# A change to a kernel

A Trainium2 kernel in Tile. Each change is traced through the code before it is run; then its result is given, and at the end why.

## The inputs

From the reference program:

~~~python
kernel_name = 'mk_adj_resnorm_d1_adj_512_9267eb'
def setup_inputs(seed: int = 0):
    np.random.seed(seed)
    _w = jnp.asarray
    def _rec_inputs():
        import jax
        import jax.numpy as jnp
        _gk = jax.random.key(seed)
        x = -0.0002928 + 1 * jax.random.normal(jax.random.fold_in(_gk, 1), (16, 1024, 512), jnp.float32)
        _w = (1.0 + jnp.arange(1024, dtype=jnp.float32)) ** -0.5
        _w = _w / _w.mean()
        _pij = jnp.clip(0.00390625 * _w[:, None] * _w[None, :], 0.0, 1.0)
        _a = jax.random.uniform(jax.random.fold_in(_gk, 2), (1024, 1024)) < _pij
        _af = _a.astype(jnp.float32)
        adj = _af
        return x, adj
    x, adj = _rec_inputs()
    def _L0_gnn_setup():
        import jax, jax.numpy as jnp
        import numpy as np
        B, N, D, H = (4, 2048, 512, 8)
        HD = D // H
        key = jax.random.key(seed)
        ks = jax.random.split(key, 10)
        x = jax.random.normal(ks[0], (B, N, D), dtype=jnp.float32)
        adj = (jax.random.uniform(ks[1], (N, N)) < 0.1).astype(jnp.float32)
        s = 1.0 / np.sqrt(D)
        Wq = jax.random.normal(ks[2], (D, D), dtype=jnp.float32) * s
        Wk = jax.random.normal(ks[3], (D, D), dtype=jnp.float32) * s
        Wv = jax.random.normal(ks[4], (D, D), dtype=jnp.float32) * s
        Wo = jax.random.normal(ks[5], (D, D), dtype=jnp.float32) * s
        bq = jnp.zeros((D,), jnp.float32)
        bk = jnp.zeros((D,), jnp.float32)
        bv = jnp.zeros((D,), jnp.float32)
        bo = jnp.zeros((D,), jnp.float32)
        return {'x': x, 'adj': adj, 'Wq': Wq, 'bq': bq, 'Wk': Wk, 'bk': bk, 'Wv': Wv, 'bv': bv, 'Wo': Wo, 'bo': bo}
    _L0_gnn_all = _L0_gnn_setup()
    _L0_gnn_in = {k: v for k, v in _L0_gnn_all.items() if k in ('Wq', 'bq', 'Wk', 'bk', 'Wv', 'bv', 'Wo', 'bo', )}
    del _L0_gnn_all
    return {
        "x": x,
        "adj": adj,
        "L0_gnn_Wq": _L0_gnn_in["Wq"],
        "L0_gnn_bq": _L0_gnn_in["bq"],
        "L0_gnn_Wk": _L0_gnn_in["Wk"],
        "L0_gnn_bk": _L0_gnn_in["bk"],
        "L0_gnn_Wv": _L0_gnn_in["Wv"],
        "L0_gnn_bv": _L0_gnn_in["bv"],
        "L0_gnn_Wo": _L0_gnn_in["Wo"],
        "L0_gnn_bo": _L0_gnn_in["bo"],
    }
~~~

## The kernel

This version passes the check below. Parts that the changes do not touch are left out, as marked.

~~~python
from contextlib import ExitStack
import concourse.bass as bass
import concourse.tile as tile
from concourse import mybir
from concourse.bass import ds, ts
from concourse.bass_types import dram_disjoint_views
from concourse.masks import make_identity
from concourse._compat import with_exitstack
F32 = mybir.dt.float32
BF16 = mybir.dt.bfloat16
I32 = mybir.dt.int32
AF = mybir.ActivationFunctionType
OP = mybir.AluOpType
AX = mybir.AxisListType
HEADS = 8
EPS = 1e-5
NEG = 1e9
LIMIT = 31.0
RANGE = 1e-25, 1e25
OWN = (2, 1, 2, 3, 4, 5, 5, 7)
BLOCKS = (0, 0, 0, 0, 0, 0, 1, 5)
DEGREE = (8, 8, 8, 8, 8, 8, 16, 80)
AHEAD = 8
KG_BUFS, Q_BUFS, QT_BUFS, PV_BUFS, Y_BUFS = 8, 5, 3, 5, 6
NO_ROW = 65536.0
LONE, ONE_KEY, ONE_KEY_AT = 64, 1, (7, 4)
LAZY = 2
SPILL = range(102, 112)
AHEAD_LAST = 11
ROWS = 3
EARLY = 13
FIRST = 11
LEAD_IN = 39
FRONT_BY = -14
SEGMENT = 64
TOP = 8
ADJ_AT = {-36: (0,), -35: (1, 2), -34: (3, 4), -33: (5,), -32: (6, 7)}
CHECKS_AT = -27
BIAS_AT = -8
REST_FROM = {7: -24, 6: -9}
PRODUCT = 0.86
SUM = 0.87
TRANSPOSE = 0.44
LEAD_SHARE = 3.3
START_SHARE = 2.0
LAST_SHARE = 3.0
P = 128
def tile_general(tc, ident, W, wk, wv, bias_qk, bo_bc, x, adj, out):
    nc = tc.nc
    B, N, D = x.shape
    HD = D // HEADS
    NPAIR = D // P
    NT = N // P
    HALF = N // 2
    scale = 1.0 / HD ** 0.5
    with tc.tile_pool(name="gwork", bufs=1) as work, tc.tile_pool(name="gsmall", bufs=2) as small, \
            tc.tile_pool(name="gpsum", bufs=1, space=bass.MemoryType.PSUM) as psum:
        W = dict(W)
        for name, w in (("k", wk), ("v", wv)):
            W[name] = work.tile([P, NPAIR, D], F32, name=f"g_w{name}")
            nc.sync.dma_start(W[name], w.rearrange("(c p) e -> p c e", p=P))
        neg_half = work.tile([P, 1], F32, name="g_neg_half")
        nc.gpsimd.memset(neg_half, -0.5)
        with tc.For_i(0, B, 1) as b:
            xs = work.tile([P, NT, D], F32, name="g_x")
            nc.sync.dma_start(xs, x[ds(b, 1), :, :].rearrange("o (t p) d -> p (o t) d", p=P))
            xT = work.tile([P, NPAIR, N], F32, name="g_xT")
            for c in range(NPAIR):
                p = psum.tile([P, 2, HALF], F32, tag="g_big", name=f"g_pxT_{c}", bufs=3)
                for t in range(NT):
                    nc.tensor.transpose(p[:, t // 4, ts(t % 4, P)], xs[:, t, ts(c, P)], ident)
                nc.vector.tensor_copy(xT[:, c, :], p.rearrange("p a n -> p (a n)"))
            v = work.tile([P, NT, D], F32, name="g_v")
            for t in range(NT):
                p = psum.tile([P, 2, HALF], F32, tag="g_big", name=f"g_pv_{t}", bufs=3)
                for c in range(NPAIR):
                    nc.tensor.matmul(p[:, 0, :], xT[:, c, ts(t, P)], W["v"][:, c, :], start=(c == 0), stop=(c == NPAIR - 1))
                nc.scalar.copy(v[:, t, :], p[:, 0, :])
            oT = work.tile([P, NPAIR, N], F32, name="g_oT")
            for hp in range(NPAIR):
                qk = []
                for i, name in enumerate("qk"):
                    p = psum.tile([P, 2, HALF], F32, tag="g_big", name=f"g_p{name}_{hp}", bufs=3)
                    for c in range(NPAIR):
                        for n in range(2):
                            nc.tensor.matmul(
                                p[:, n, :], W[name][:, c, ts(hp, P)], xT[:, c, ts(n, HALF)],
                                start=(c == 0), stop=(c == NPAIR - 1),
                            )
                    s = work.tile([P, N], F32, tag=f"g_{name}T", name=f"g_{name}T_{hp}")
                    k = i * NPAIR + hp
                    nc.vector.tensor_scalar(
                        s, p.rearrange("p a n -> p (a n)"), bias_qk[:, k:k + 1], scale if i == 0 else 1.0,
                        op0=OP.add, op1=OP.mult,
                    )
                    qk.append(s)
                q, k = qk
                for qt in range(NT):
                    m = work.tile([P, N], F32, tag="g_m", name=f"g_m_{hp}_{qt}", bufs=2)
                    nc.sync.dma_start(m, adj[ds(qt * P, P), :])
                    nc.gpsimd.tensor_scalar(m, m, -1.0, NEG, op0=OP.add, op1=OP.mult)
                    av = psum.tile([P, P], F32, tag="g_av", name=f"g_av_{hp}_{qt}")
                    for h in range(2):
                        sc = psum.tile([P, 2, HALF], F32, tag="g_big", name=f"g_sc_{hp}_{qt}_{h}", bufs=3)
                        for n in range(2):
                            nc.tensor.matmul(
                                sc[:, n, :], q[ts(h, HD), ts(qt, P)], k[ts(h, HD), ts(n, HALF)], start=True, stop=True
                            )
                        e = work.tile([P, N], F32, tag="g_e", name=f"g_e_{hp}_{qt}_{h}", bufs=2)
                        st = small.tile([P, 3], F32, name="g_st")
# ... lines 111 to 117 left out
                        pt = psum.tile([P, 2, HALF], F32, tag="g_big", name=f"g_pt_{hp}_{qt}_{h}", bufs=3)
                        for t in range(NT):
                            nc.tensor.transpose(pt[:, t // 4, ts(t % 4, P)], e[:, ts(t, P)], ident)
                        eT = work.tile([P, NT, P], F32, tag="g_eT", name=f"g_eT_{hp}_{qt}_{h}", bufs=2)
# ... lines 122 to 128 left out
            for t in range(NT):
                p = psum.tile([P, 2, HALF], F32, tag="g_big", name=f"g_po_{t}", bufs=3)
# ... lines 131 to 135 left out
                stats = small.tile([P, nc.vector.BN_STATS_DIM], F32, name="g_stats")
                mv = small.tile([P, nc.vector.BN_AGGR_DIM], F32, name="g_mv")
                nc.vector.bn_stats(stats, y)
                nc.vector.bn_aggr(mv, stats)
                rstd = small.tile([P, 1], F32, name="g_rstd")
# ... lines 141 to 159 left out
):
    nc = tc.nc
    B, N, D = x.shape
    HD = D // HEADS
    NPAIR = D // P
    NT = N // P
    HALF = N // 2
# ... lines 167 to 169 left out
    NS = sum(BLOCKS)
    NB = NS + sum(OWN)
    first = [sum(BLOCKS[:t]) for t in range(NT)]
    SHORT = [t for t in range(NT) if not BLOCKS[t]]
    SHORT_KEYS = max(OWN[t] for t in SHORT)
# ... lines 175 to 177 left out
        own.append(own[-1] + (OWN[t - 1] if t > len(SHORT) else SHORT_KEYS))
    NK = own[-1] + OWN[-1]
    NBT = NB - OWN[ONE_KEY]
    assert OWN[ONE_KEY] == 1 and BLOCKS[ONE_KEY] == 0
    const = ctx.enter_context(tc.tile_pool(name="const", bufs=1))
    ident = const.tile([P, P], F32, name="ident")
    make_identity(nc, ident)
    W = {}
    for name in "qo":
        W[name] = const.tile([P, NPAIR, D], F32, name=f"w{name}")
    bias_qk = const.tile([P, 2 * NPAIR], F32, name="bias_qk")
    bo_bc = const.tile([P, D], F32, name="bo_bc")
    flag = const.tile([1, 1], I32, name="flag")
    def broadcast(t, v):
        nc.scalar.dma_start(t, bass.AP(tensor=v.tensor, offset=v.offset, ap=[[0, P], [1, D]]))
    def load_w(t, w):
        nc.scalar.dma_start(t, w.rearrange("(c p) e -> p c e", p=P))
    with ExitStack() as main:
        one = main.enter_context(tc.tile_pool(name="one", bufs=1))
        work = main.enter_context(tc.tile_pool(name="work", bufs=1))
        small = main.enter_context(tc.tile_pool(name="small", bufs=4))
        psum = main.enter_context(tc.tile_pool(name="psum", bufs=1, space=bass.MemoryType.PSUM))
        dram = main.enter_context(tc.tile_pool(name="dram", bufs=1, space=bass.MemoryType.DRAM))
        def fill_psum(name):
            return psum.tile([P, HALF], F32, tag="fill", name=name, bufs=4)
        neg_half = one.tile([P, 1], F32, name="neg_half")
        nc.gpsimd.memset(neg_half, -0.5)
        neg_one = one.tile([P, 1], F32, name="neg_one")
        nc.gpsimd.memset(neg_one, -1.0)
        mean = one.tile([P, 1], F32, name="mean")
        nc.gpsimd.memset(mean, 1.0 / N)
        SPAN = N
        place = one.tile([P, SPAN], F32, name="place")
        nc.gpsimd.iota(place, pattern=[[1, SPAN]], base=1, channel_multiplier=0, allow_small_or_imprecise_dtypes=True)
        placed = one.tile([P, max(BLOCKS)], F32, name="placed")
        nc.gpsimd.iota(placed, pattern=[[P, max(BLOCKS)]], base=1, channel_multiplier=1, allow_small_or_imprecise_dtypes=True)
        query = one.tile([P, NT], F32, name="query")
        nc.gpsimd.iota(query, pattern=[[P, NT]], base=0, channel_multiplier=1, allow_small_or_imprecise_dtypes=True)
        before = one.tile([P, P], F32, name="before")
        bq_bc = one.tile([P, D], F32, name="bq_bc")
        bk_norm = one.tile([P, 1], F32, name="bk_norm")
        B11, B21, B22, T1, T2, T3, T4 = (
            work.tile([P, 2, D], F32, tag=name, name=name, bufs=1) for name in ("b11", "b21", "b22", "t1", "t2", "t3", "t4")
        )
        B12 = [None]
        sums = one.tile([P, NS, P], F32, name="sums")
        key_row = one.tile([P, NS + NK], I32, name="key_row")
        query_row, query_row0 = (one.tile([P, NS], I32, name=name) for name in ("query_row", "query_row0"))
        absent = one.tile([P, NK], F32, name="absent")
        check = one.tile([P, 2 * NT + 2], F32, name="check")
        lone = one.tile([P, 1], F32, name="lone")
        lone_norm = one.tile([P, B], F32, name="lone_norm")
        ends = one.tile([P, 2, B], F32, name="ends")
        asked, ranked = (one.tile([P, NT, 2 + TOP], F32, name=name) for name in ("asked", "ranked"))
        key, rank = (one.tile([P, NT], F32, name=name) for name in ("key", "rank"))
        rank_row, asked_row = (one.tile([P, NT], I32, name=name) for name in ("rank_row", "asked_row"))
        ADJ = []
        gmax = one.tile([P, B], F32, name="gmax")
        kv_rows = [dram.tile([N + 1, 2 * D], F32, name=f"kv_rows_{i}") for i in range(ROWS)]
        q_rows = [dram.tile([N, D], F32, name=f"q_rows_{i}") for i in range(ROWS)]
        order = dram.tile([N, 2 + TOP], F32, name="order")
        kv_views = [dram_disjoint_views(rows, NT) for rows in kv_rows]
        order_views = dram_disjoint_views(order, NT)
        out_views = dram_disjoint_views(out, B * NT)
        x_rows = x.rearrange("b n d -> (b n) d")
        spill = [dram.tile([P, D], F32, name=f"spill_{i}") for i in range(len(SPILL))]
        residual = [dram.tile([P, D], F32, name=f"residual_{i}") for i in range(B * NT - SPILL[0])]
        zeros = work.tile([P, D + HEADS], F32, tag="pv0", name="zeros", bufs=3)
        nc.gpsimd.memset(zeros, 0.0)
        bias_rows = work.tile([2 * NPAIR, D + HEADS], F32, tag="pv0", name="bias_rows", bufs=3)[:, 0:P]
        bv_rows = work.tile([NPAIR, D + HEADS], F32, tag="pv0", name="bv_rows", bufs=3)[:, 0:P]
        def loads():
            load_w(W["q"], wq)
            broadcast(bq_bc, bq)
            nc.vector.tensor_scalar(bq_bc, bq_bc, scale, None, op0=OP.mult)
            yield
            B12[0] = work.tile([P, 2, D], F32, tag="kv", name="b12", bufs=5)
            load_w(B11, wk[0:HD2, :])
            load_w(B21, wk[HD2:D, :])
            load_w(B12[0], wv[0:HD2, :])
            load_w(B22, wv[HD2:D, :])
            for _ in range(5):
                yield
            load_w(W["o"], wo)
            for i in range(ROWS):
                nc.scalar.dma_start(kv_rows[i][N:N + 1, 0:D], zeros[0:1, 0:D])
                if i:
                    nc.scalar.dma_start(q_rows[i][ds(ONE_KEY * P, P), :], zeros[:, 0:D])
            nc.vector.tensor_scalar(before, place[:, 0:P], -1.0, query[:, 0:1], op0=OP.add, op1=OP.is_gt)
            yield
            nc.vector.tensor_tensor(T1, B12[0], B11, op=OP.subtract)
            nc.vector.tensor_tensor(T2, B22, T1, op=OP.subtract)
            combined.append(True)
            yield
            nc.vector.tensor_tensor(T3, B22, B12[0], op=OP.subtract)
            nc.vector.tensor_tensor(T4, B21, T2, op=OP.subtract)
            yield
            broadcast(bo_bc, bo)
            nc.scalar.dma_start(bias_rows[0:NPAIR, :], bq.rearrange("(c p) -> c p", p=P))
            nc.scalar.dma_start(bias_rows[NPAIR:, :], bk.rearrange("(c p) -> c p", p=P))
            nc.scalar.dma_start(bv_rows, bv.rearrange("(c p) -> c p", p=P))
        def bias_setup():
            bk_bc = work.tile([P, D], F32, tag="y", name="bk_bc", bufs=Y_BUFS)
            broadcast(bk_bc, bk)
            yield
            n4 = small.tile([P, NPAIR], F32, name="bk_norms", bufs=1)
            nc.vector.tensor_tensor(bk_bc, bk_bc, bk_bc, op=OP.mult)
            nc.vector.tensor_reduce(n4, bk_bc.rearrange("p (h d) -> p h d", d=P), axis=AX.X, op=OP.add)
            nc.vector.tensor_reduce(bk_norm, n4, axis=AX.X, op=OP.max)
            yield
            pb = fill_psum("pb")
            nc.tensor.transpose(pb[:, 0:2 * NPAIR], bias_rows, ident[:2 * NPAIR, :2 * NPAIR])
            nc.tensor.transpose(pb[:, 2 * NPAIR:3 * NPAIR], bv_rows, ident[:NPAIR, :NPAIR])
            yield
            nc.vector.tensor_copy(bias_qk, pb[:, 0:2 * NPAIR])
            bv_col = one.tile([P, NPAIR], F32, name="bv_col")
            nc.vector.tensor_copy(bv_col, pb[:, 2 * NPAIR:3 * NPAIR])
            bvb = work.tile([P, NPAIR, P], F32, tag="y", name="bvb", bufs=Y_BUFS)
            nc.vector.tensor_copy(bvb, bv_col[:, :, None].to_broadcast([P, NPAIR, P]))
            yield
            pb = fill_psum("pb3")
            for c in range(NPAIR):
                nc.tensor.matmul(pb, bvb[:, c, :], W["o"][:, c, :], start=(c == 0), stop=(c == NPAIR - 1))
            yield
            nc.vector.tensor_tensor(bo_bc, pb, bo_bc, op=OP.add)
        now, plan, rest, urgent, known, waiting, combined = [0], {}, {}, [], [], [], []
        def later(k, fn):
            plan.setdefault(now[0] + k, []).append(fn)
        def later_last(k, fn):
            rest.setdefault(now[0] + k, []).append(fn)
        def most(t, scratch, copied):
            nc.vector.tensor_tensor(scratch, ADJ[t], place, op=OP.mult)
            nc.vector.max(out=asked[:, t, 2:], in_=scratch)
            nc.scalar.activation(copied, ADJ[t], AF.Copy, accum_out=asked[:, t, 1:2])
        def ranks():
            yield
            for t in range(NT):
                ADJ.append(work.tile([P, N], F32, tag="kvg", name=f"adj_{t}", bufs=KG_BUFS))
                nc.gpsimd.dma_start(ADJ[t], adj[ds(t * P, P), :])
            nc.gpsimd.dma_start(order.rearrange("(p t) c -> p (t c)", p=P), zeros[:, 0:(2 + TOP) * NT])
            nc.vector.tensor_copy(asked[:, :, 0], query)
            keys, row = (work.tile([P, N], F32, tag="kv", name=name, bufs=5) for name in ("keys", "key_of"))
            while now[0] <= max(ADJ_AT):
                for t in ADJ_AT.get(now[0], ()):
                    most(t, keys, row)
                yield
            nc.vector.scalar_tensor_tensor(key, asked[:, :, 1], float(N), query, op0=OP.mult, op1=OP.add)
            nc.vector.tensor_copy(keys.rearrange("p (t q) -> p t q", t=NT), key[:, :, None].to_broadcast([P, NT, P]))
            yield
            pk = [fill_psum(f"pkeys_{i}") for i in range(2)]
            for t in range(NT):
                nc.tensor.matmul(pk[t // 4][:, ts(t % 4, P)], keys[:, ts(t, P)], ident, start=True, stop=True)
            for i in range(2):
                nc.scalar.copy(row[:, ts(i, HALF)], pk[i])
            yield
            def scatter(t):
                nc.gpsimd.indirect_dma_start(
                    out=order_views[t], out_offset=bass.IndirectOffsetOnAxis(ap=rank_row[:, t:t + 1], axis=0),
                    in_=asked[:, t, :], in_offset=None,
                )
            for t in range(NT):
                nc.vector.scalar_tensor_tensor(
                    keys, row, key[:, t:t + 1], place[:, 0:1].to_broadcast([P, N]), op0=OP.is_lt, op1=OP.min, accum_out=rank[:, t:t + 1]
                )
                if t:
                    nc.vector.tensor_copy(rank_row[:, t - 1:t], rank[:, t - 1:t])
                    scatter(t - 1)
                if t % 3 == 2:
                    yield
            nc.vector.tensor_copy(rank_row[:, NT - 1:NT], rank[:, NT - 1:NT])
            scatter(NT - 1)
            yield
            nc.sync.dma_start(ranked[:, 2:, :], order[2 * P:, :].rearrange("(t p) c -> p t c", p=P))
            nc.sync.dma_start(ranked[0:LONE, 0, :], order[0:LONE, :])
            nc.sync.dma_start(ranked[LONE:, 0, :], order[LONE + P:2 * P, :])
            nc.sync.dma_start(ranked[:, ONE_KEY, :], order[LONE:LONE + P, :])
            yield
            yield
            nc.vector.tensor_copy(asked_row, ranked[:, :, 0])
            known.append(True)
            nc.vector.tensor_scalar(lone, ranked[:, 0, 1:2], 0.0, None, op0=OP.is_le)
            nc.vector.tensor_scalar(check[:, 2 * NT:2 * NT + 1], ranked[:, 1, 1:2], 0.0, None, op0=OP.is_le)
            short = len(SHORT)
            off = small.tile([P, NT, 1], F32, name="no_key", bufs=1)
            nc.vector.tensor_scalar(off, ranked[:, :, 2:3], 0.0, N + 1.0, op0=OP.is_le, op1=OP.mult)
            nc.vector.tensor_tensor(ranked[:, :, 2:3], ranked[:, :, 2:3], off, op=OP.add)
            nc.vector.tensor_scalar(ranked[:, :, 2:], ranked[:, :, 2:], -1.0, None, op0=OP.add)
            yield
            for tiles, K in ((slice(0, short), SHORT_KEYS), *((slice(t, t + 1), OWN[t]) for t in range(short, NT))):
                n = tiles.stop - tiles.start
                rows, at = ranked[:, tiles, 2:2 + K], own[tiles.start]
                missing = absent[:, at:at + n * K].rearrange("p (t k) -> p t k", t=n)
                nc.vector.tensor_scalar(missing, rows, 0.0, None, op0=OP.is_lt)
                nc.vector.scalar_tensor_tensor(
                    key_row[:, NS + at:NS + at + n * K].rearrange("p (t k) -> p t k", t=n), missing, NO_ROW, rows,
                    op0=OP.mult, op1=OP.max,
                )
            nc.vector.tensor_scalar(absent, absent, -NEG, None, op0=OP.mult)
            for t in SHORT:
                nc.vector.tensor_scalar(
                    check[:, NT + t:NT + t + 1], ranked[:, t, 1:2], -float(OWN[t]), 0.0, op0=OP.add, op1=OP.max
                )
            listed.update(SHORT)
        def checks():
            for t in range(NT):
                a = ADJ[t]
                nc.scalar.activation(a, a, AF.Square, bias=neg_one, scale=2.0)
                nc.scalar.activation(a, a, AF.Square, bias=neg_one, accum_out=check[:, t:t + 1])
                yield
        listed = set()
        def edges(t):
            nb, J, K = BLOCKS[t], DEGREE[t], OWN[t]
            tag, bufs = ("kvg", KG_BUFS) if J > 16 else ("kv", 5)
            v = work.tile([P, N], F32, tag=tag, name=f"codes_{t}", bufs=bufs)
            nc.gpsimd.indirect_dma_start(
                out=v, out_offset=None, in_=adj, in_offset=bass.IndirectOffsetOnAxis(ap=asked_row[:, t:t + 1], axis=0)
            )
            for _ in range(3):
                yield
            nc.vector.tensor_tensor(v, v, place, op=OP.mult)
            of = v[:, 0:nb * P]
            st = small.tile([P, 4], F32, name="est")
            deg, end, lim, off = (st[:, i:i + 1] for i in range(4))
            kl = small.tile([P, J + 3], F32, tag=f"kl{J}", name=f"kl_{t}", bufs=1)
            yield
            if J > SEGMENT:
                assert J <= N // SEGMENT * 16 <= D
                found = work.tile([P, D], F32, tag="o", name=f"found_{t}", bufs=2)[:, 0:N // SEGMENT * 16]
                for i in range(N // SEGMENT):
                    piece, top = v[:, ts(i, SEGMENT)], found[:, ts(i, 16)]
                    nc.vector.max(out=top[:, 0:8], in_=piece)
                    nc.vector.scalar_tensor_tensor(piece, piece, top[:, 7:8], piece, op0=OP.is_lt, op1=OP.mult)
                    nc.vector.max(out=top[:, 8:16], in_=piece)
                    if i % 4 == 3:
                        yield
                v = found
            for r in range(J // 8):
                nc.vector.max(out=kl[:, ts(r, 8)], in_=v)
                if r < J // 8 - 1:
                    nc.vector.scalar_tensor_tensor(
                        v, v, kl[:, r * 8 + 7:r * 8 + 8], v, op0=OP.is_lt, op1=OP.mult
                    )
                    if J <= SEGMENT or r % 3 == 2:
                        yield
            if J > SEGMENT:
                nc.vector.tensor_scalar(found[:, 0:J], kl[:, 0:J], 0.0, None, op0=OP.is_gt)
                nc.vector.tensor_reduce(st[:, 0:1], found[:, 0:J], axis=AX.X, op=OP.add)
                nc.vector.tensor_tensor(check[:, 2 * NT + 1:], ranked[:, t, 1:2], st[:, 0:1], op=OP.subtract)
            nc.vector.tensor_scalar(deg, ranked[:, t, 1:2], -float(K), 0.0, op0=OP.add, op1=OP.max)
            yield
            po = fill_psum(f"poff_{t}")
            nc.tensor.matmul(po[:, 0:1], before, deg, start=True, stop=True)
            yield
            nc.vector.tensor_copy(off, po[:, 0:1])
            nc.vector.tensor_scalar(kl[:, J:J + 1], po[:, 0:1], -float(K), None, op0=OP.add)
            nc.vector.tensor_copy(kl[:, J + 1:J + 2], ranked[:, t, 0:1])
            nc.vector.tensor_copy(kl[:, J + 2:J + 3], query[:, t:t + 1])
            nc.vector.tensor_tensor(end, off, deg, op=OP.add)
            nc.vector.tensor_scalar(lim, end, -float(nb * P), 0.0, op0=OP.add, op1=OP.max)
            nc.vector.scalar_tensor_tensor(
                check[:, NT + t:NT + t + 1], deg, float(K - J), lim, op0=OP.add, op1=OP.max
            )
            o, span = of, place[:, 0:nb * P]
            nc.vector.tensor_scalar(o, span, off, None, op0=OP.is_gt)
            nc.vector.scalar_tensor_tensor(o, span, end, o, op0=OP.is_le, op1=OP.mult)
            yield
            step = min(nb, HALF // (J + 3))
            assert step * J <= D
            for i0 in range(0, nb, step):
                n = min(step, nb - i0)
                g0 = first[t] + i0
                pg = fill_psum(f"pe_{t}_{i0}")
                g = pg[:, 0:n * (J + 3)].rearrange("p (n j) -> p n j", n=n)
                for i in range(n):
                    nc.tensor.matmul(g[:, i, :], of[:, ts(i0 + i, P)], kl, start=True, stop=True)
                yield
                e = small.tile([P, 2, n], F32, tag=f"ee{n}", name=f"ee_{t}_{i0}", bufs=1)
                m = work.tile([P, D], F32, tag="qk", name=f"em_{t}_{i0}", bufs=2)[:, 0:n * J].rearrange("p (n j) -> p n j", n=n)
                nc.vector.tensor_tensor(e[:, 0, :], placed[:, i0:i0 + n], g[:, :, J], op=OP.subtract)
                nc.vector.tensor_tensor(
                    m, place[:, None, 0:J].to_broadcast([P, n, J]), e[:, 0, :, None].to_broadcast([P, n, J]),
                    op=OP.is_equal,
                )
                nc.vector.tensor_tensor(m, g[:, :, 0:J], m, op=OP.mult)
                nc.vector.tensor_reduce(e[:, 1, :], m, axis=AX.X, op=OP.add)
                nc.vector.tensor_scalar(e[:, 1, :], e[:, 1, :], -1.0, None, op0=OP.add)
                nc.vector.tensor_scalar(e[:, 0, :], e[:, 1, :], 0.0, NO_ROW, op0=OP.is_lt, op1=OP.mult)
                nc.vector.tensor_tensor(key_row[:, g0:g0 + n], e[:, 1, :], e[:, 0, :], op=OP.max)
                nc.vector.tensor_copy(query_row[:, g0:g0 + n], g[:, :, J + 2])
                nc.vector.tensor_copy(query_row0[:, g0:g0 + n], g[:, :, J + 1])
            for i0 in range(0, nb, 4):
                n = min(4, nb - i0)
                pt = fill_psum(f"pof_{t}_{i0}")
                for i in range(n):
                    nc.tensor.transpose(pt[:, ts(i, P)], of[:, ts(i0 + i, P)], ident)
                yield
                nc.scalar.copy(
                    sums[:, first[t] + i0:first[t] + i0 + n, :], pt[:, 0:n * P].rearrange("p (n q) -> p n q", n=n)
                )
            listed.add(t)
        X, XT, SX, KV, VSUM, NRM, Y, OT, PS = {}, {}, {}, {}, {}, {}, {}, {}, {}
        set_up = {}
        def load_x(b, t):
            if b < B:
                if b and not known:
                    waiting.append((b, t))
                    return
                X[b, t] = work.tile([P, D], F32, tag="x", name=f"x_{b}_{t}", bufs=3)
                if b:
                    gather_x(X[b, t], b, t)
                else:
                    nc.sync.dma_start(X[b, t], x[b, ds(t * P, P), :])
        def transpose_x(b, t):
            def pe():
                xs = X.pop((b, t))
                p = fill_psum(f"pxT_{b}_{t}")
                for c in range(NPAIR):
                    nc.tensor.transpose(p[:, ts(c, P)], xs[:, ts(c, P)], ident)
                def out():
                    XT[b, t] = work.tile([P, D], F32, tag="xT", name=f"xT_{b}_{t}", bufs=4)
                    nc.scalar.copy(XT[b, t], p)
                    n = b * NT + t + 3
                    if b * NT + t >= SPILL[0]:
                        nc.sync.dma_start(residual[b * NT + t - SPILL[0]], xs)
                        later(2, lambda: load_x(n // NT, n % NT))
                    else:
                        load_x(n // NT, n % NT)
                    if t % 2 and (b, t) != (0, 1):
                        later(1, combine)
                def combine():
                    s = [work.tile([P, HD2], F32, tag=f"s{i}", name=f"s{i}_{b}_{t}", bufs=1 + i // 4) for i in (1, 2, 3, 4)]
                    x0, x1 = XT[b, t - 1], XT[b, t]
                    nc.vector.tensor_tensor(s[0], x1[:, 0:HD2], x1[:, HD2:D], op=OP.add)
                    nc.vector.tensor_tensor(s[2], x0[:, 0:HD2], x1[:, 0:HD2], op=OP.subtract)
                    nc.vector.tensor_tensor(s[1], s[0], x0[:, 0:HD2], op=OP.subtract)
                    nc.vector.tensor_tensor(s[3], x0[:, HD2:D], s[1], op=OP.subtract)
                    SX[b, t // 2] = s
                later(1, out)
            return [(TRANSPOSE, pe, lambda: (b, t) in X)]
        def product(name, lhs, w, out):
            def unit(c):
                if c == 0:
                    PS[name] = fill_psum(name)
                p = PS[name]
                nc.tensor.matmul(p, lhs(c), w[:, c, :], start=(c == 0), stop=(c == NPAIR - 1))
                if c == NPAIR - 1:
                    del PS[name]
                    later(1, lambda: out(p))
            return [(PRODUCT, lambda c=c: unit(c), None) for c in range(NPAIR)]
        def squares(name, s, sums, scale=1.0):
            for h in range(NPAIR):
                sq = work.tile([P, P], F32, tag="sq", name=f"sq_{name}_{h}", bufs=2)
                nc.scalar.activation(sq, s[:, ts(h, P)], AF.Square, scale=scale, accum_out=sums[:, h:h + 1])
        def norm(b, t, k):
            if b not in NRM:
                NRM[b] = work.tile([P, NT, NPAIR], F32, tag="nrm", name=f"nrm_{b}", bufs=2)
            squares(f"k_{b}_{t}", k, NRM[b][:, t, :])
        def pair(b, j):
            tt = 2 * j, 2 * j + 1
            R = {}
            def new_kv(i):
                KV[b, tt[i]] = work.tile([P, 2 * D], F32, tag="kv", name=f"kv_{b}_{tt[i]}", bufs=5)
                return KV[b, tt[i]]
            def out_q(i, p):
                assert gathered[0] >= NBT * (b - ROWS + 1)
                tag, bufs = ("q", 2) if b or j else ("y", Y_BUFS)
                q = work.tile([P, D], F32, tag=tag, name=f"q_{b}_{tt[i]}", bufs=bufs)
                nc.vector.scalar_tensor_tensor(q, p, scale, bq_bc, op0=OP.mult, op1=OP.add)
                later(1, lambda: nc.sync.dma_start(q_rows[b % ROWS][ds(tt[i] * P, P), :], q))
            def out_k(i, p):
                kv = new_kv(i)
                nc.scalar.copy(kv[:, 0:D], p)
                later_last(1, lambda: norm(b, tt[i], kv[:, 0:D]))
            def out_v(i, p):
                nc.scalar.copy(KV[b, tt[i]][:, D:], p)
                send(i)
# ... lines 554 to 567 left out
            def add_v():
                kv = [KV.pop((b, t))[:, D:] for t in tt]
                if j == 0:
                    VSUM[b] = work.tile([P, D], F32, tag="vsum", name=f"vsum_{b}", bufs=1)
                    nc.vector.tensor_tensor(VSUM[b], kv[0], kv[1], op=OP.add)
                else:
                    for v in kv:
                        nc.vector.tensor_tensor(VSUM[b], VSUM[b], v, op=OP.add)
            def mean_pe():
                p = fill_psum(f"pm_{b}")
                nc.tensor.matmul(p[0:1, :], mean, VSUM.pop(b), start=True, stop=True)
                def out():
                    m = work.tile([1, D], F32, tag="q", name=f"mean_{b}", bufs=2)
                    nc.scalar.copy(m, p[0:1, :])
                    nc.sync.dma_start(kv_rows[b % ROWS][N:N + 1, D:], m)
                    set_up[b] = True
                    nc.vector.tensor_reduce(gmax[:, b:b + 1], NRM.pop(b), axis=AX.XY, op=OP.max)
                later(1, out)
            def lhs(i):
                return lambda c: XT[b, tt[i]][:, ts(c, P)]
# ... lines 588 to 594 left out
                def plain(i, name, top, bottom, out):
                    def unit(c):
                        if c == 0:
                            PS[name] = fill_psum(name)
                        w = top() if c < 2 else bottom
                        nc.tensor.matmul(PS[name], XT[b, tt[i]][:, ts(c, P)], w[:, c % 2, :], start=(c == 0), stop=(c == 3))
                        if c == 3:
                            p = PS.pop(name)
                            later(1, lambda: out(i, p))
                    return [(PRODUCT, lambda c=c: unit(c), None) for c in range(NPAIR)]
# ... lines 605 to 610 left out
            def a(i, h):
                return XT[b, tt[i]][:, ts(h, HD2)]
            def unit(bank, left, right, first, after, need):
                def pe():
                    if first:
                        R[bank] = fill_psum(f"p{bank}_{b}_{j}") if bank[0] == "p" else psum.tile(
                            [P, HALF], F32, tag=bank, name=f"{bank}_{b}_{j}", bufs=1
                        )
                    l = left()
                    for c in range(2):
                        nc.tensor.matmul(
                            R[bank], l[:, ts(c, P)], right[:, c, :], start=(first and c == 0), stop=(c == 1),
                            skip_group_check=True,
                        )
                    later(1, after)
                return [(2 * PRODUCT, pe, lambda: (need is None or need in R) and (b, j) in SX and bool(combined))]
            def temp(name):
                R[name] = work.tile([P, D], F32, tag=name, name=f"{name}_{b}_{j}", bufs=1)
                return R[name]
            def out_e():
                nc.scalar.copy(temp("e"), R["x"])
            def out_w():
                nc.vector.tensor_tensor(temp("w"), R["p6"], R["e"], op=OP.add)
            def out_g():
                nc.vector.tensor_tensor(temp("g"), R["p7"], R["w"], op=OP.add)
            def out_k1():
                kv = KV[b, tt[1]]
                nc.vector.tensor_tensor(kv[:, 0:D], R["p4"], R["g"], op=OP.add)
                send(1)
                later_last(1, lambda: norm(b, tt[1], kv[:, 0:D]))
            def out_v1():
                nc.vector.tensor_tensor(new_kv(1)[:, D:], R["z"], R["g"], op=OP.add)
                R["v1"] = True
            def out_v0():
                nc.vector.tensor_tensor(KV[b, tt[0]][:, D:], R["z"], R["w"], op=OP.add)
                send(0)
            def s(i):
                return lambda: SX[b, j][i - 1]
# ... lines 649 to 661 left out
        def gather_x(y, b, t):
            nc.gpsimd.indirect_dma_start(
                out=y, out_offset=None, in_=x_rows,
                in_offset=bass.IndirectOffsetOnAxis(ap=asked_row[:, t:t + 1], axis=0), element_offset=b * N * D,
            )
        def load_y(b, t, k=None):
            if k is None:
                Y[b, t] = work.tile([P, D], F32, tag="y", name=f"y_{b}_{t}", bufs=Y_BUFS)
            else:
                Y[b, t] = work.tile([P, 2, D], F32, tag=f"t{k % 4 + 1}", name=f"y_{b}_{t}", bufs=1)[:, 0, :]
            loaded[b, t] = now[0]
            if b * NT + t >= SPILL[0]:
                nc.sync.dma_start(Y[b, t], residual[b * NT + t - SPILL[0]])
            else:
                gather_x(Y[b, t], b, t)
        def reload(b, t, k):
            OT[b, t] = work.tile([P, D], F32, tag="ewg"[k % 3], name=f"oTs_{b}_{t}", bufs=1)
            nc.sync.dma_start(OT[b, t], spill[b * NT + t - SPILL[0]])
            load_y(b, t, k)
            later(2, lambda: done.append((b, t)))
        def finish(b, t):
            biased = not fronts and now[0] < total
            if now[0] >= total:
                nc.vector.tensor_tensor(Y[b, t], Y[b, t], bo_bc, op=OP.add)
            fronts_then = bool(fronts)
            def out(p):
                OT.pop((b, t))
                y = Y[b, t]
                single = fronts or now[0] > total + 3
                if single:
                    st = small.tile([P, 5], F32, name="stats", bufs=6)
                else:
                    second = bool(half)
                    if not second:
                        half.append([small.tile([P, 2, 5], F32, name="stats_2", bufs=3)])
# ... lines 697 to 703 left out
                def spread():
                    sq = work.tile([P, D], F32, tag="ysq", name=f"ysq_{b}_{t}", bufs=1)
                    nc.scalar.activation(sq, y, AF.Square, bias=st[:, 0:1], scale=-float(D), accum_out=st[:, 2:3])
                def variance():
                    nc.vector.tensor_scalar(st[:, 2:3], st[:, 2:3], 1.0 / D ** 3, EPS, op0=OP.mult, op1=OP.add)
                def power():
                    nc.gpsimd.tensor_tensor(st[:, 3:4], st[:, 2:3], neg_half, op=OP.pow)
                def shift():
                    nc.vector.scalar_tensor_tensor(
                        st[:, 4:5], st[:, 0:1], -1.0 / D, st[:, 3:4], op0=OP.mult, op1=OP.mult
                    )
                def norm_out():
                    nc.scalar.activation(y, y, AF.Identity, bias=st[:, 4:5], scale=st[:, 3:4])
                    later(2, store)
                def store():
                    nc.gpsimd.indirect_dma_start(
                        out=out_rows[b, t], out_offset=bass.IndirectOffsetOnAxis(ap=asked_row[:, t:t + 1], axis=0),
                        in_=y, in_offset=None, element_offset=b * N * D,
                    )
                    del Y[b, t]
# ... lines 724 to 733 left out
                    def powers():
                        nc.gpsimd.tensor_tensor(
                            st2[:, :, 3:4], st2[:, :, 2:3], neg_half[:, :, None].to_broadcast([P, 2, 1]), op=OP.pow
                        )
                    def shifts():
                        mate_shift()
                        shift()
# ... lines 741 to 748 left out
                    def alone():
                        if half and half[0] is mine:
                            half.pop()
                            power()
                            later(2, shift)
                            later_last(3, norm_out)
# ... lines 755 to 757 left out
                def bias():
                    nc.tensor.matmul(
                        PS[f"po_{b}_{t}"], ident[:, 0:1].to_broadcast([P, P]), bo_bc, start=False, stop=False
                    )
# ... lines 762 to 765 left out
        def gather_q(q, b, rows):
            nc.gpsimd.indirect_dma_start(
                out=q, out_offset=None, in_=q_rows[b % ROWS], in_offset=bass.IndirectOffsetOnAxis(ap=rows, axis=0)
            )
        def gather(n):
            b, t, i = blocks[n]
            assert i < OWN[t] or t in listed
            if (t, i) == (ONE_KEY_AT[0], 0):
                g = NS + own[ONE_KEY]
                V1[b] = work.tile([P, D], F32, tag="qt", name=f"v1_{b}", bufs=Q_BUFS)
# ... lines 776 to 779 left out
            if i == 0:
                tag, bufs = ("qs", QT_BUFS) if fronts or t % 2 else ("x", 3)
                QT[b, t] = work.tile([P, D], F32, tag=tag, name=f"qt_{b}_{t}", bufs=bufs)
# ... lines 783 to 788 left out
            else:
                g = first[t] + i - OWN[t]
                tag, bufs = ("qt", Q_BUFS) if fronts or i % 2 else ("xT", 4)
                QG[n] = work.tile([P, D], F32, tag=tag, name=f"qg_{n}", bufs=bufs)
                gather_q(QG[n], b, (query_row if b else query_row0)[:, g:g + 1])
            tag, bufs = ("kvg", KG_BUFS) if fronts or n % 5 % 2 == 0 else ("kv", 5)
            KG[n] = work.tile([P, 2 * D], F32, tag=tag, name=f"kvg_{n}", bufs=bufs)
            nc.gpsimd.indirect_dma_start(
# ... lines 797 to 800 left out
        S = {}
        QK = {}
        def products(n):
            b, t, i = blocks[n]
            if t == 0 and i == 0:
                norms = small.tile([P, NPAIR], F32, tag="lone", name=f"lone_{b}", bufs=1)
                later_last(0, lambda q=QT[b, t]: squares(f"q_{b}", q, norms, lone))
                later(2, lambda: nc.vector.tensor_reduce(lone_norm[:, b:b + 1], norms, axis=AX.X, op=OP.max))
            if i < OWN[t]:
                q = QT[b, t] if i < OWN[t] - 1 else QT.pop((b, t))
            else:
                q = QG.pop(n)
            QK[n] = work.tile([P, D], F32, tag="qk", name=f"qk_{n}", bufs=2)
            nc.vector.tensor_tensor(QK[n], q, KG[n][:, 0:D], op=OP.mult)
        def scores(n):
            S[n] = small.tile([P, HEADS], F32, tag="s", name=f"s_{n}", bufs=4)
            nc.vector.tensor_reduce(S[n], QK.pop(n).rearrange("p (h d) -> p h d", d=HD), axis=AX.X, op=OP.add)
        def exponentials(n):
            b, t, i = blocks[n]
            if i == 0:
                PV[n] = work.tile([P, D + HEADS], F32, tag="pv0", name=f"pv_{n}", bufs=3)
            else:
                PV[n] = work.tile([P, D + HEADS], F32, tag="pv", name=f"pv_{n}", bufs=PV_BUFS)
            bias = absent[:, own[t] + i:own[t] + i + 1] if i < OWN[t] else 0.0
            nc.scalar.activation(PV[n][:, D:], S.pop(n), AF.Exp, bias=bias)
        def by_act(n):
            b, t, i = blocks[n]
            return 0 < i < OWN[t] or n < total - NBT and (n % 2 == 0 or n < NBT // 2)
        def weigh(n):
            v, pv = KG.pop(n), PV[n]
            if by_act(n):
                for h in range(HEADS):
                    nc.scalar.activation(
                        pv[:, ts(h, HD)], v[:, ds(D + h * HD, HD)], AF.Copy, scale=pv[:, D + h:D + h + 1]
                    )
                return
            nc.vector.tensor_tensor(
                pv[:, 0:D].rearrange("p (h d) -> p h d", d=HD),
                v[:, D:].rearrange("p (h d) -> p h d", d=HD),
                pv[:, D:, None].to_broadcast([P, HEADS, HD]), op=OP.mult,
            )
        def add_own(n):
            b, t, i = blocks[n]
            pv = PV.pop(n)
            if i == 0:
                PV[b, t] = pv
            else:
                nc.vector.tensor_tensor(PV[b, t], PV[b, t], pv, op=OP.add)
        def add_up(n):
            b, t, i = blocks[n]
            i -= OWN[t]
            if i == 0:
                PSUM[b, t] = psum.tile([P, 2, HALF], F32, tag="sum", name=f"sum_{b}_{t}", bufs=1)
            m, pv = sums[:, first[t] + i, :], PV.pop(n)
            kw = dict(start=(i == 0), stop=(i == BLOCKS[t] - 1))
            nc.tensor.matmul(PSUM[b, t][:, 0, 0:HD2], m, pv[:, 0:HD2], **kw)
            nc.tensor.matmul(PSUM[b, t][:, 1, 0:HD2 + HEADS], m, pv[:, HD2:], **kw)
        def normalise(b, t):
            pv = PV.pop((b, t))
            o = work.tile([P, D], F32, tag="o", name=f"o_{b}_{t}", bufs=2)
            if t == 0:
                RDEN[b] = small.tile([P, NT - 1, HEADS], F32, tag="rden", name=f"rden_{b}", bufs=1)
            r = RDEN[b][:, t - (t > ONE_KEY), :]
            if BLOCKS[t]:
                s = PSUM.pop((b, t))
                nc.vector.tensor_tensor(r, s[:, 1, HD2:HD2 + HEADS], pv[:, D:], op=OP.add)
                nc.vector.tensor_tensor(
                    o.rearrange("p (a d) -> p a d", a=2), s[:, :, 0:HD2], pv[:, 0:D].rearrange("p (a d) -> p a d", a=2),
# ... lines 869 to 874 left out
            nc.vector.tensor_tensor(
                o.rearrange("p (h d) -> p h d", d=HD), pv[:, 0:D].rearrange("p (h d) -> p h d", d=HD),
                r[:, :, None].to_broadcast([P, HEADS, HD]), op=OP.mult,
            )
            turn(b, t, o)
# ... lines 880 to 883 left out
        def turn(b, t, o):
            def transpose():
# ... lines 886 to 888 left out
                def out():
                    OT[b, t] = work.tile([P, D], F32, tag="oT", name=f"oT_{b}_{t}", bufs=LAZY + 2)
                    nc.scalar.copy(OT[b, t], p)
                    if b * NT + t in SPILL:
                        later(1, lambda: nc.sync.dma_start(spill[b * NT + t - SPILL[0]], OT.pop((b, t))))
                        spilled.append((b, t))
                    else:
                        later(1, lambda: done.append((b, t)))
# ... lines 897 to 900 left out
        def guard():
            g = small.tile([P, 4], F32, name="g", bufs=1)
# ... lines 903 to 910 left out
            m = small.tile([4, 1], F32, name="gm", bufs=1)
# ... lines 912 to 916 left out
            r = small.tile([1, 10], F32, name="r", bufs=1)
# ... lines 918 to 929 left out
            nc.vector.tensor_tensor(r[:, 6:7], r[:, 4:5], r[:, 8:9], op=OP.mult)
            while now[0] <= total:
                yield
            g = small.tile([P, 4], F32, name="gr", bufs=1)
# ... lines 934 to 947 left out
        def load_of(n):
            b, t, i = blocks[n]
            had = 2.0 + (not by_act(min(n + 1, total - 1))) + (0 < i < OWN[t])
            if i == 0:
                had += 3.0 if BLOCKS[blocks[n - 1][1]] else 1.3
            return had
        def paced(share, n):
            b0 = min(n // NBT, B - 1) * NBT
            return share * load_of(n) * NBT / sum(load_of(m) for m in range(b0, b0 + NBT)) if n < total else share
        prep = {}
        for t, n in REST_FROM.items():
            prep.setdefault(n, []).append(edges(t))
        prep.setdefault(BIAS_AT, []).append(bias_setup())
        prep.setdefault(CHECKS_AT, []).append(checks())
        preps = [loads(), ranks()]
        prep.setdefault((B - 1) * NBT, []).append(guard())
        with tc.manual_schedule():
# ... lines 965 to 969 left out
            batch_time = fronts_time / B
            finishing, last_finish, reloads, last_reload = [], -LEAD_IN, 0, 0
            fronts_end = (B - 1) * NBT - 12
            credit = 0.0
            for t in range(3):
                load_x(0, t)
            n = -LEAD_IN
            while n < total or plan or rest or urgent or done or finishing or spilled or not guarded:
                now[0] = n
                if n < 0:
                    share = START_SHARE if n > FRONT_BY else LEAD_SHARE if n > -LEAD_IN else TRANSPOSE * 1.5
                elif n >= SPILL[0] // NT * NBT + NBT:
                    share = sum(u[0] for u in fronts) / max(fronts_end - n, 1) + NS * SUM / NBT if fronts else LAST_SHARE
# ... lines 983 to 989 left out
                if 0 <= n + 4 < total:
                    products(n + 4)
                while gathered[0] < min(n + (AHEAD if fronts else AHEAD_LAST) + 1, total) and blocks[gathered[0]][0] in set_up:
                    gather(gathered[0])
                    gathered[0] += 1
# ... lines 995 to 1021 left out
                first_unit = True
                while credit > 0 or urgent:
                    if urgent and not (first_unit and fronts):
                        urgent.pop(0)()
# ... lines 1026 to 1048 left out
                credit = min(credit, 2 * share)
                while known and waiting:
                    load_x(*waiting.pop(0))
                preps += prep.pop(n, [])
# ... lines 1053 to 1059 left out
_INS = ['x', 'adj', 'L0_gnn_Wq', 'L0_gnn_bq', 'L0_gnn_Wk', 'L0_gnn_bk', 'L0_gnn_Wv', 'L0_gnn_bv', 'L0_gnn_Wo', 'L0_gnn_bo']
_OUTS = [((16, 1024, 512), 'float32')]
def kernel(**inputs):
# ... lines 1063 to 1069 left out
    for name in _INS:
        a = _np.ascontiguousarray(inputs[name])
        arrays[f"in_{name}_dram"] = a
        args.append(nc.dram_tensor(f"in_{name}_dram", a.shape, _mybir.dt.from_np(a.dtype), kind="ExternalInput").ap())
    for i, (shape, dtype) in enumerate(_OUTS):
        dt = _mybir.dt.from_np(_np.dtype(dtype))
        args.append(nc.dram_tensor(f"out_{i}_dram", shape, dt, kind="ExternalOutput").ap())
# ... lines 1077 to 1082 left out
~~~

## The check

Each version is built for the chip and then run in the instruction-level simulator with its race detector on. The run must end, and the outputs must be finite and agree with the reference within bounds. A version can fail by a data race, a semaphore race, a deadlock, NaN or inf, wrong values, a read of memory that it has not written, or a refusal by the build. The simulator fills memory that was never written with NaN and refuses most reads of bytes that still belong to an earlier tile. Tile gives a tile its slot at its first write; tiles of one tag take their slots in the order in which the code first writes them, while other ready work may be reordered; a deadlock over slots is found when the kernel is built.

## Change 1, to the kernel above

~~~diff
--- before.py
+++ after.py
@@ -30,14 +30,15 @@
 ROWS = 3
 EARLY = 13
 FIRST = 11
-LEAD_IN = 39
-FRONT_BY = -14
+LEAD_IN = 35
+FRONT_BY = -10
 SEGMENT = 64
 TOP = 8
-ADJ_AT = {-36: (0,), -35: (1, 2), -34: (3, 4), -33: (5,), -32: (6, 7)}
-CHECKS_AT = -27
-BIAS_AT = -8
-REST_FROM = {7: -24, 6: -9}
+ADJ_AT = {-32: (0,), -31: (1, 2), -30: (3, 4), -29: (5,), -28: (6, 7)}
+CHECKS_AT = -23
+BIAS_AT = 0
+REST_FROM = {7: -20, 6: -1}
+REST_ON = -3
 PRODUCT = 0.86
 SUM = 0.87
 TRANSPOSE = 0.44
@@ -280,6 +281,7 @@
             bk_bc = work.tile([P, D], F32, tag="y", name="bk_bc", bufs=Y_BUFS)
             broadcast(bk_bc, bk)
             yield
+            yield
             n4 = small.tile([P, NPAIR], F32, name="bk_norms", bufs=1)
             nc.vector.tensor_tensor(bk_bc, bk_bc, bk_bc, op=OP.mult)
             nc.vector.tensor_reduce(n4, bk_bc.rearrange("p (h d) -> p h d", d=P), axis=AX.X, op=OP.add)
@@ -294,6 +296,7 @@
             nc.vector.tensor_copy(bv_col, pb[:, 2 * NPAIR:3 * NPAIR])
             bvb = work.tile([P, NPAIR, P], F32, tag="y", name="bvb", bufs=Y_BUFS)
             nc.vector.tensor_copy(bvb, bv_col[:, :, None].to_broadcast([P, NPAIR, P]))
+            yield
             yield
             pb = fill_psum("pb3")
             for c in range(NPAIR):
@@ -411,6 +414,8 @@
                     if i % 4 == 3:
                         yield
                 v = found
+                while now[0] < REST_ON:
+                    yield
             for r in range(J // 8):
                 nc.vector.max(out=kl[:, ts(r, 8)], in_=v)
                 if r < J // 8 - 1:
@@ -425,6 +430,7 @@
                 nc.vector.tensor_tensor(check[:, 2 * NT + 1:], ranked[:, t, 1:2], st[:, 0:1], op=OP.subtract)
             nc.vector.tensor_scalar(deg, ranked[:, t, 1:2], -float(K), 0.0, op0=OP.add, op1=OP.max)
             yield
+            yield
             po = fill_psum(f"poff_{t}")
             nc.tensor.matmul(po[:, 0:1], before, deg, start=True, stop=True)
             yield
@@ -440,6 +446,7 @@
             o, span = of, place[:, 0:nb * P]
             nc.vector.tensor_scalar(o, span, off, None, op0=OP.is_gt)
             nc.vector.scalar_tensor_tensor(o, span, end, o, op0=OP.is_le, op1=OP.mult)
+            yield
             yield
             step = min(nb, HALF // (J + 3))
             assert step * J <= D
~~~

### Trace

1. Hunks in order.
- Constants: `LEAD_IN` 39 to 35, `FRONT_BY` -14 to -10, `ADJ_AT` and `CHECKS_AT` four steps later. Tags "kvg", "kv".
- `BIAS_AT` -8 to 0. Tags "y", "fill", "pv0" (through `bias_rows`, `bv_rows`), and `bo_bc`, `bk_norm`.
- `REST_FROM`: tile 7 from -24 to -20, tile 6 from -9 to -1. New `REST_ON = -3`.
- `bias_setup`: a yield after the `bk_bc` broadcast and another before `pb3`.
- `edges`: a wait until `REST_ON` for the long tile, a yield before `poff`, a yield before `pe`. Tags "o", "kvg", "kv", "kl80", "fill", "qk".

2. Lead-in. Steps -34 to -10 are 25 steps at 3.3, as -38 to -14 were: 82.5 of credit both ways. Up to step -5 the old code adds nine steps at 2.0 and the new code five, so 100.5 becomes 92.5. Is batch 0 set up before `products(0)` at -4? The unit list is partly left out, so this stays a tightness without a finding.

3. Adjacency and checks. `adj_0` to `adj_7` fill the eight "kvg" slots. `checks` uses `adj_0` at -23, and `codes_7` is gathered at -20, the same three-step distance as before. The last `most` is at -28, before the checks overwrite `ADJ[t]`. Closed by the common shift of four.

4. `edges(7)`. Gather at -20, multiply at -17, four groups of four pieces at -16 to -13, then the wait. Rounds 0-2 run at -3, 3-5 at -2, 6-8 at -1, and the last round with `deg` at 0. `poff_7` is at 2, `off` at 3, `pe` at 5, `key_row` and the first `pof` at 6, the last copy and `listed.add` at 8. In ascending order tile 7 starts at block 22 and its shared blocks at 29, gathered at step 21. For tile 6: gather -1, multiply 2, rounds 3 and 4, `poff` 6, `off` 7, `pe` 9, rows 10, listed 11. Block 21 is gathered at 13. The assertion in `gather` holds under that order.

5. Does `codes_7` starve "kvg"? It now lives until about step 7, while gathers run eight blocks ahead. `gather(7)` would be the ninth live tile. It can wait for the `weigh` of the oldest block, which needs only earlier gathers. That is a stall. The `found` tile holds one of two "o" slots until step 0, before the first `normalise`, so that is harmless.

6. `bias_setup` by hand. Step 0: `bk_bc`. Step 1: nothing. Step 2: norms. Step 3: `nc.tensor.transpose(pb[:, 0:2 * NPAIR], bias_rows, ...)` and the one that reads `bv_rows`. Step 4: copies and `bvb`. Step 6: `pb3`. Step 7: `bo_bc`. Before the change the two transposes stood at -6. Does the late `bo_bc` harm values? It already holds `bo`, and all biases are zero in the inputs, so no.

7. Who else wants the slots of `bias_rows` and `bv_rows`? Both are `tag="pv0"`, `bufs=3`, and so is `zeros`. They are written in `loads()` early in the lead-in, so their slots stay held until the transposes at step 3. `zeros` is last read by the early DMAs into `kv_rows`, `q_rows` and `order`, so its slot is free by the main loop.

8. The next users: `PV[n] = work.tile([P, D + HEADS], F32, tag="pv0", name=f"pv_{n}", bufs=3)` in `exponentials` for every block with `i == 0`. `normalise` creates `RDEN[b]` (one buffer) only at `t == 0`, so tile 0 is the first of its batch. `OWN[0]` is 2 and `BLOCKS[0]` is 0, so the second block with `i == 0` is block 2.

9. Step numbers. `products(n + 4)` is printed, so `products(2)` is at step -2. `load_of` counts `by_act(n + 1)`, which suggests `weigh(n + 1)` at step n and the exponentials a step sooner: `exponentials(0)` about -2, `exponentials(2)` about 0, the third start (block 4) about 2. The exact calls are left out, but all lie between the product and the addition.

10. Slots at `exponentials(2)`. The first holds `pv_0`, kept as `PV[b, t]` until `normalise(0, 0)`, which must follow `add_own(1)` at about step 1. The second is `bias_rows`, the third `bv_rows`. None is free. The Exp on ScalarE therefore waits for `normalise(0, 0)` or the step-3 transposes. In the passing code those transposes were at -6 and both slots were free by now.

11. Can those releases happen first? The Trainium skill gives ScalarE and VectorE strict FIFO queues, with matmuls starting and completing in program order. Behind the blocked Exp on ScalarE stand the `XT` copies, which empty "fill" banks, `out_e`, which empties bank "x", and other evacuations for steps 0 to 2. `weigh(2)` at about step 1 needs the Exp, whichever engine runs it, so VectorE or ScalarE stops there too. By the inferred order, `normalise(0, 0)` follows it on VectorE.

12. TensorE before the step-3 transposes must issue the front units of steps 0 to 3, at about two units of cost a step or more, plus `poff_7` at step 2. These take "fill" tiles from only four slots, and they need `XT` and `SX` tiles made by ScalarE and VectorE. With the evacuations stuck behind the Exp, TensorE stops before it reaches `pb`, which itself needs a "fill" slot. The cycle is: Exp waits for the slot of `bias_rows`, its reader waits behind front units, and those wait for evacuations behind the Exp. Since the code runs under `tc.manual_schedule()`, the written order is presumably kept. Whether a reordering could rescue it is not printed.

13. Remaining places. The "y" tag has six slots; two are borrowed briefly at 0 to 2 and 4 to 6, while few `Y` tiles are live. "fill" receives `pof`, `pb3` and `poff_6` together at step 6, which is crowded, but their readers at step 7 depend on earlier TensorE work. "qk" gets one extra tile at 6, read and written on VectorE in order. Engine and operand legality is unchanged, since no new instruction appears.

14. Weighing. Values, rows and assertions appear sound, and tracked dependencies cover the moved reads, so races and stale reads are unlikely. The first fault met is the three-slot "pv0" tag: two slots are kept for `bias_rows` and `bv_rows` until step 3, while the weighted values of tile 2's first block need one near step 0. The forecast is a slot deadlock found at build. The remaining doubt is the hidden call order of the loop and whether other work can pass the blocked Exp.

Verdict before the run: it deadlocks (chance of passing: 30 in 100).

### Result

The version deadlocked.

~~~text
DeadlockException: Deadlock detected!
Tile pv_2_969 (needed by I-970, InstActivation from kernel.py::832) is waiting for a slot of tag 'pv0' of pool 'work' (bufs=3); all of that tag's slots are held by bias_rows_165, bv_rows_166, pv_0_905.
Tile kvg_8_1015 (needed by I-1018, InstDMACopy from kernel.py::803) is waiting for a slot of tag 'kvg' of pool 'work' (bufs=8); all of that tag's slots are held by codes_7_530, kvg_1_826, kvg_2_834, kvg_3_838, kvg_4_874, kvg_5_909, kvg_6_936, kvg_7_977.
If the tiles on a line above must be live at the same time, raise bufs= for their tag or give some of them another tag.
  line 1084, in kernel: with _tile.TileContext(nc) as tc:
~~~

## Trying a fix

Steps 7 and 10 found this: of the three pv0 slots, bias_rows_165, bv_rows_166 and pv_0_905 block pv_2_969. The kvg_8_1015 line likely follows from the stopped Exp. A repair must keep bias rows off pv0 until step 3; idle ysq can hold both without added space.

~~~diff
--- before.py
+++ after.py
@@ -246,6 +246,6 @@
         zeros = work.tile([P, D + HEADS], F32, tag="pv0", name="zeros", bufs=3)
         nc.gpsimd.memset(zeros, 0.0)
-        bias_rows = work.tile([2 * NPAIR, D + HEADS], F32, tag="pv0", name="bias_rows", bufs=3)[:, 0:P]
-        bv_rows = work.tile([NPAIR, D + HEADS], F32, tag="pv0", name="bv_rows", bufs=3)[:, 0:P]
+        all_rows = work.tile([2 * NPAIR, D], F32, tag="ysq", name="bias_rows", bufs=1)
+        bias_rows, bv_rows = all_rows[:, 0:P], all_rows[0:NPAIR, P:2 * P]
         def loads():
             load_w(W["q"], wq)
~~~

Both row sets share one 512-column tile at disjoint columns, starting at partition 0, so pv0 is left to the weighted values once zeros is free. The first ysq write in spread follows normalisation, transposition and the output product, likely after the step-3 transposes. No slot is added. The remaining risk is a second wait, on kvg while codes_7 lives, or on the four fill slots around step 6; both appear to have independent readers. Chance of passing: 73 in 100.

The patched version passed the check.

The run confirms that taking the bias rows off pv0 suffices, and that `kvg_8` waited only as a consequence, since kvg is unchanged. The patch cures the fault with the moved schedule intact, though the patched version was not run on a chip. It ties the single ysq slot until the transposes; that its first other writer comes later rests partly on left-out calls. The try's "must" is too strict: transposes as early as those before the change would also release both slots; moving the rows keeps the moved schedule and adds no slot.

## Why change 1 failed

The rule stated with the check is that a tile takes its slot at its first write; with a full tag, that write waits for the last use of some holder. Before the change, the two transposes at step -6 released both row tiles before the main loop's first pv0 tiles were written. The build refuses the order because none of the three holders can be released before the waiting write; that their releases stand behind it in the engines' order is inferred, since the loop's calls are partly left out.

On a chip. The build stops while the instructions are being ordered, so no program exists and nothing reaches a chip.

The trace in hindsight. The forecast was right, and by the real cause. Step 10 decided it: the three holders that it lists are those the message shows.

Step 5 is false in "needs only earlier gathers". `weigh` also reads `pv[:, D + h:D + h + 1]`, which the Exp writes. Its conclusion, a stall and no deadlock by itself, is borne out by the patched version, which leaves `codes_7` and the kvg tag as they were.

Step 11 errs in "`normalise(0, 0)` follows it on VectorE", where "it" is `weigh(2)`. `by_act(2)` is true, since 2 is even and below `total - NBT`, so `weigh(2)` is ScalarE work. More likely `normalise(0, 0)` waits through `add_own(1)` for `weigh(1)`, also ScalarE work and likely queued behind the blocked Exp.

Steps 9, 11 and 12 rested on the left-out loop order, and no line of the message names the "fill" chain of step 12. The result settles the doubt of steps 12 and 14: nothing rescued the blocked Exp. The shorter lead-in of step 2 and the crowding of step 13 did not fail the patched version.

To carry over. When setup work is moved later into the main loop, list every tile it keeps alive until its last reader, including tiles written much earlier. Then count those slots against the loop's first tiles of the same tag, and follow what each release needs before calling a full tag a stall.
